# A change to a kernel

A Trainium2 kernel in raw Bass. Each change is traced through the code before it is run; then its result is given, and at the end why.

## The inputs

From the reference program:

~~~python
kernel_name = 'mk_gps_d2_gnn_r8_9a500f'
~~~

The reference program's inputs, by name, type and shape:

~~~text
x: float32 [12500, 256]
src: int32 [212500]
dst: int32 [212500]
edge_weight: float32 [212500]
L0_gnn_W: float32 [256, 256]
L0_gnn_b: float32 [256]
L0_gnn_gamma: float32 [256]
L0_gnn_beta: float32 [256]
L0_mix_Wqkv: float32 [256, 768]
L0_mix_Wout: float32 [256, 256]
L0_mix_gamma: float32 [256]
L0_ffn_router_w: float32 [8, 256]
L0_ffn_w1: float32 [8, 256, 256]
L0_ffn_b1: float32 [8, 256]
L0_ffn_w2: float32 [8, 256, 256]
L0_ffn_b2: float32 [8, 256]
L1_gnn_W: float32 [256, 256]
L1_gnn_bias: float32 [256]
L1_mix_Wq: float32 [256, 256]
L1_mix_bq: float32 [256]
L1_mix_Wk: float32 [256, 256]
L1_mix_bk: float32 [256]
L1_mix_Wv: float32 [256, 256]
L1_mix_bv: float32 [256]
L1_mix_Wo: float32 [256, 256]
L1_mix_bo: float32 [256]
L1_mix_W1: float32 [256, 1024]
L1_mix_b1: float32 [1024]
L1_mix_W2: float32 [1024, 256]
L1_mix_b2: float32 [256]
L1_mix_ln1_g: float32 [256]
L1_mix_ln1_b: float32 [256]
L1_mix_ln2_g: float32 [256]
L1_mix_ln2_b: float32 [256]
L1_ffn_W_fx: float32 [256, 512]
L1_ffn_b_fx: float32 [512]
L1_ffn_W_x: float32 [256, 512]
L1_ffn_b_x: float32 [512]
L1_ffn_W_slice: float32 [64, 64]
L1_ffn_b_slice: float32 [64]
L1_ffn_W_q: float32 [64, 64]
L1_ffn_W_k: float32 [64, 64]
L1_ffn_W_v: float32 [64, 64]
L1_ffn_W_out: float32 [512, 256]
L1_ffn_b_out: float32 [256]
L1_ffn_temperature: float32 [1, 8, 1, 1]
~~~

## The kernel

This version passes the check below. Parts that the changes do not touch are left out, as marked.

~~~python
import concourse.bass as bass
from concourse import mybir
from contextlib import ExitStack
F32 = mybir.dt.float32
I32 = mybir.dt.int32
U32 = mybir.dt.uint32
BF16 = mybir.dt.bfloat16
ALU = mybir.AluOpType
ACT = mybir.ActivationFunctionType
AX = mybir.AxisListType
P = 125
LANES = 128
SPARE_RECS = 208
TABLE_ROWS = 12544
TS = 4
D = 256
H2 = 128
STEPS = 72
GRP = 6
GRPS = STEPS // GRP
SG = 120
# ... lines 22 to 26 left out
    def sb(name, shape, dt=F32):
        return ctx.enter_context(nc.sbuf_tensor(f"{stage}_{name}", shape, dt))
# ... lines 29 to 31 left out
    def sem(name):
        used.append(nc.alloc_semaphore(f"{stage}_{name}"))
        return used[-1]
# ... lines 35 to 40 left out
def records(nc, k):
    CR, NT, ROWS = k.CR, k.NT, k.ROWS
    with ExitStack() as ctx:
        sb, pb, sem = allocators(nc, ctx, "rec")
# ... lines 45 to 142 left out
def plan(nc, k, layer):
    NT, ROWS, NS = k.NT, k.ROWS, k.NS
    NG = NS // SG
    CR = ROWS // NT
    NB = NT + 1
    with ExitStack() as ctx:
        sb, pb, sem = allocators(nc, ctx, f"plan{layer}")
# ... lines 150 to 155 left out
        before = sb("before", [NB, 1])
# ... lines 157 to 216 left out
        def _(eng):
# ... lines 218 to 227 left out
            if layer == 0:
                eng.wait_ge(before_ready, 1)
                eng.nop(nofuse=True)
                eng.indirect_dma_start(out=cut_i[:], out_offset=None, in_=k.dst_rows,
                                       in_offset=bass.IndirectOffsetOnAxis(ap=before_i[:, 0:1], axis=0))\
                   .then_inc(cut_in, 16)
            eng.wait_ge(rows_ready, 1)
            eng.nop(nofuse=True)
            for g in range(NG):
                for out, rows in fetches:
                    eng.indirect_dma_start(out=out[:, g, :], out_offset=None, in_=rows,
                                           in_offset=bass.IndirectOffsetOnAxis(ap=row_i[:, g:g + 1], axis=0))\
                       .then_inc(edges_in[g], 16)
        @block.vector
        def _(eng):
# ... lines 243 to 248 left out
            if layer == 0:
                link(eng.tensor_copy(k.lanes[:, :, :], k.lane[0:P, :].unsqueeze(2).to_broadcast([P, 128, GRP])))
            link(eng.memset(k.src_p[:, :], 0))
            link(eng.memset(k.dloc_p[:, NS:], -1.0))
            link(eng.memset(k.w_p[:, NS:], 0.0))
# ... lines 254 to 274 left out
            else:
# ... lines 276 to 280 left out
                link(eng.tensor_tensor(before[:], before[:], cut_lt[:, 0:1], ALU.subtract))
# ... lines 282 to 287 left out
            eng.tensor_tensor(jump[:, 1:2], first[:], last[:], ALU.subtract).then_inc(ends_ready, 1)
# ... lines 289 to 292 left out
            steps = ps_small[0:SG, 128:128 + 2 * NG].rearrange("p (g c) -> p g c", c=2)
            link(eng.tensor_scalar(k.tile_of[:], steps[:, :, 0], -1.0, None, ALU.add))
            link(eng.tensor_tensor(row_f[:], steps[:, :, 1], step_of[:], ALU.add))
# ... lines 296 to 301 left out
            for g in range(NG):
# ... lines 303 to 310 left out
                for n, out in enumerate((k.src_p[0:P, :], k.dloc_p, k.w_p)):
# ... lines 312 to 334 left out
                for n, tile in enumerate((src_f, dst_f, w_f)):
                    mm = eng.transpose(ps_t[0:P, n, (g % 2) * 256:(g % 2) * 256 + SG], tile[:, g % 2, :],
                                       k.ident[0:SG, 0:SG])
                mm.then_inc(turned, 1)
def degrees_and_key_max(nc, k):
    with ExitStack() as ctx:
        sb, pb, sem = allocators(nc, ctx, "deg")
        wk = sb("wk", [128, 2, D])
        lane16 = sb("lane16", [P, 128], BF16)
        neg_half = sb("neg_half", [P, TS])
        xt = sb("x_tiles", [P, TS, D])
        st = sb("stats", [P, TS, 6])
        mv = sb("mean_var", [P, TS, 2])
        ve = sb("var_eps", [P, TS])
        rs = sb("rstd_now", [P, TS])
# ... lines 350 to 356 stand in the diff
        hot_lo = sb("hot_lo", [P, k.RPS, 10], BF16)
        zeros = sb("b_zeros", [P, 40], BF16)
        ps_T = [pb(f"ps_T{n}", [128, 2, P]) for n in range(2)]
        ps_k = [pb(f"ps_k{n}", [P, D]) for n in range(2)]
        ps_deg = [pb(f"ps_deg{n}", [128, STEPS // 2, 3]) for n in range(2)]
        ps_hist = pb("ps_hist", [10, 4, 10])
# ... lines 363 to 369 stand in the diff
        rstd_ready = sem("rstd_ready")
        rstd_used = sem("rstd_used")
        mv_free = sem("mv_free")
        xn_ready = sem("xn_ready")
        T_done = sem("T_done")
        xnT_ready = sem("xnT_ready")
        k_done = sem("k_done")
        kmax_done = sem("kmax_done")
        hot_ready = sem("hot_ready")
        deg_done = sem("deg_done")
        split_steps = sem("split_steps")
        split_ready = sem("split_ready")
        deg_kept = sem("deg_kept")
        digits_ready = sem("digits_ready")
        hist_done = sem("hist_done")
        hist_zero = sem("hist_zero")
        row_kept = sem("row_kept")
        block = ctx.enter_context(nc.Block())
# ... lines 388 to 488 stand in the diff
            eng.tensor_copy(k.hist[:, :, :], ps_hist[:, :, :])
        @block.scalar
        def _(eng):
            eng.sem_inc(xnT_ready, 2)
            eng.sem_inc(row_kept, TS)
            with eng.Fori(0, k.NSUP) as i:
                for j in range(TS):
                    eng.wait_ge(T_done, i * TS + j + TS + 1)
                    eng.wait_ge(k_done, i * TS + j + 1)
                    eng.copy(xnT[:, j % 2, :, :], ps_T[j % 2][:, :, :]).then_inc(xnT_ready, 1)
                    eng.copy(k.sums[:, bass.ds(i * TS + j, 1), :].rearrange("p a d -> p (a d)"), xn[:, j, :])\
                       .then_inc(row_kept, 1)
        @block.tensor
# ... lines 502 to 517 stand in the diff
                eng.wait_ge(xn_ready, i * TS + j + 1)
                eng.wait_ge(xnT_ready, i * TS + j + 1)
                for c in range(2):
                    mm = eng.transpose(ps_T[j % 2][:, c, :], xn[:, j, c * H2:(c + 1) * H2], k.ident[0:P, 0:P])
                mm.then_inc(T_done, 1)
            def keys(i, j):
                eng.wait_ge(xnT_ready, i * TS + j + 3)
                eng.wait_ge(kmax_done, i * TS + j + 1)
                for c in range(2):
                    mm = eng.matmul(ps_k[j % 2][:, :], xnT[:, j % 2, c, :], wk[:, c, :], start=(c == 0), stop=(c == 1))
                mm.then_inc(k_done, 1)
            eng.wait_ge(w_in, 16)
            eng.wait_ge(hist_zero, 1)
# ... lines 531 to 547 stand in the diff
                                    skip_group_check=True)
                mm.then_inc(hist_done, 1)
def degree_scales(nc, k):
    NG = k.NS // SG
    with ExitStack() as ctx:
        sb, pb, sem = allocators(nc, ctx, "scale")
        deg_T = sb("deg_T", [SG, 2, 128])
        tile_hot = sb("tile_hot", [SG, NG, k.NT])
        degs = sb("degs", [k.NT, P])
        neg_half = sb("neg_half2", [k.NT, P])
        dinv_T = sb("dinv_T", [k.NT, P])
        kcol = sb("kcol", [128, 2])
        krow = sb("krow", [1, D])
        ones = sb("ones_row", [1, P])
        ps_t = [pb(f"ps_degT{n}", [SG, 128]) for n in range(2)]
        ps_deg = pb("ps_degs", [k.NT, P])
        ps_dinv = pb("ps_dinv", [P, k.NT])
        ps_k = pb("ps_kT", [128, 2, P])
# ... lines 566 to 593 left out
        def _(eng):
# ... lines 595 to 600 left out
            for q in range(4):
                ins = eng.tensor_tensor(spread[:, q, :, :],
                                        k.hist[:, q, :].unsqueeze(1).to_broadcast([10, 10, 10]),
                                        k.ident[0:10, 0:10].unsqueeze(2).to_broadcast([10, 10, 10]), ALU.mult)
# ... lines 605 to 612 left out
            link(eng.tensor_tensor(k.rank_start[:, 0, :], incl[:], total[:], ALU.subtract))
# ... lines 614 to 620 left out
            eng.tensor_reduce(kcol[:], ps_k[:, :, :], AX.X, ALU.max).then_inc(kcol_ready, 1)
# ... lines 622 to 627 left out
            eng.tensor_scalar(degs[:], ps_deg[:, :], 1.0, None, ALU.add).then_inc(degs_ready, 1)
# ... lines 629 to 640 left out
        def _(eng):
            for c in range(2):
                mm = eng.transpose(ps_k[:, c, :], k.key_max[:, c * H2:(c + 1) * H2], k.ident[0:P, 0:P])
# ... lines 644 to 655 left out
            def turn(g):
                if g >= 2:
                    eng.wait_ge(kept, g - 1)
                eng.transpose(ps_t[g % 2][:, :], k.deg_step[:, g * SG:(g + 1) * SG], k.ident[:, :]).then_inc(turned, 1)
            turn(0)
            for g in range(NG):
# ... lines 662 to 665 left out
                mm = eng.matmul(ps_deg[:, :], tile_hot[:, g, :], deg_T[:, g % 2, 0:P], start=(g == 0),
# ... lines 667 to 670 left out
def scale_rows(nc, k):
    with ExitStack() as ctx:
        sb, pb, sem = allocators(nc, ctx, "table")
        scaled = [sem(f"c_scaled{n}") for n in range(2)]
        stored = [sem(f"c_stored{i}") for i in range(k.NSUP)]
# ... lines 676 to 678 left out
        cuts = (slice(0, SG), slice(SG, P))
# ... lines 680 to 682 left out
        def _(eng):
# ... lines 684 to 686 left out
            for i in range(k.NSUP):
# ... lines 688 to 693 left out
        def _(eng):
            for i in range(0, k.NSUP, 2):
# ... lines 696 to 698 left out
            for i in range(k.NSUP):
# ... lines 700 to 702 left out
        def _(eng):
            for i in range(1, k.NSUP, 2):
# ... lines 705 to 710 left out
class Aggregation:
    RING = 3 * GRP
    RES = 3
    def __init__(self, nc, k, sb, pb, sem, table):
        self.nc, self.k, self.table = nc, k, table
        self.idx = [sb(f"idx{n}", [LANES, STEPS // 2], I32) for n in range(2)]
        self.rows = sb("gathered", [LANES, self.RING, D])
        self.lay = sb("lay", [P, 2, GRP, P])
        self.dl = sb("dloc_now", [P, STEPS + GRP])
        self.wl = sb("w_now", [P, STEPS + GRP])
# ... lines 721 to 727 left out
    def take_indices(self, i, half, first=False):
        eng, k = self.nc.scalar, self.k
        hs = STEPS // 2
        if not first:
            eng.wait_ge(self.multiplied, (i - 1) * STEPS + half * hs + hs + self.RING)
        eng.copy(self.idx[half][:], k.src_p[:, bass.ds(i * STEPS + half * hs, hs)]).then_inc(self.idx_ready, 1)
    def gather_group(self, i, half, g):
        eng = self.nc.gpsimd
        hs = STEPS // 2
        if g * GRP == half * hs:
            eng.wait_ge(self.idx_ready, i * 2 + half + 1)
            eng.nop(nofuse=True)
        eng.wait_ge(self.multiplied, i * STEPS + g * GRP + GRP)
        eng.nop(nofuse=True)
        for l in range(GRP):
            s = g * GRP + l
            eng.indirect_dma_start(
                out=self.rows[:, s % self.RING, :], out_offset=None, in_=self.table,
                in_offset=bass.IndirectOffsetOnAxis(ap=self.idx[half][:, s - half * hs:s - half * hs + 1], axis=0))\
# ... lines 747 to 750 left out
    def vector_start(self):
        self.nc.vector.sem_inc(self.added, self.RES)
    def take_local(self, i, turn, first=False):
        eng, k = self.nc.vector, self.k
        if not first:
            eng.wait_ge(self.lay_ready, i * GRPS + 1)
        eng.tensor_copy(self.dl[:], k.dloc_p[:, bass.ds(i * STEPS, STEPS + GRP)]).then_inc(self.local_ready, 1)
        eng.tensor_copy(self.wl[:], k.w_p[:, bass.ds(i * STEPS, STEPS + GRP)]).then_inc(self.local_ready, 1)
        eng.wait_ge(self.local_ready, turn * 2 + 2)
    def build(self, i, g, l):
        eng, k = self.nc.vector, self.k
        s = g * GRP + l
        if l == 0:
            eng.wait_ge(self.multiplied, i * STEPS + g * GRP + self.RING - GRP)
        ins = eng.tensor_scalar(self.lay[:, g % 2, l, :], k.lane[0:P, 0:P], self.dl[:, s:s + 1], self.wl[:, s:s + 1],
                                ALU.is_equal, ALU.mult)
        if l == GRP - 1:
            ins.then_inc(self.lay_ready, 1)
    def add(self, i, g, l):
        eng, k = self.nc.vector, self.k
# ... lines 771 to 776 left out
        eng.wait_ge(self.added, i * STEPS + s + self.RES)
        eng.wait_ge(self.multiplied, i * STEPS + s + self.RING + 1)
# ... lines 779 to 781 left out
    def tensor_start(self):
        self.nc.tensor.sem_inc(self.multiplied, self.RING)
    def multiply(self, i, g, half):
        eng = self.nc.tensor
        if half == 0:
            eng.wait_ge(self.lay_ready, i * GRPS + g + 1)
            eng.wait_ge(self.gathered[g % 3], (i * (GRPS // 3) + g // 3 + 1) * 16 * GRP)
        for l in range(half * GRP // 2, (half + 1) * GRP // 2):
            s = g * GRP + l
            eng.wait_ge(self.added, i * STEPS + s + 1)
# ... lines 792 to 795 left out
def sum_layer0(nc, k):
# ... lines 797 to 799 left out
    with ExitStack() as ctx:
        sb, pb, sem = allocators(nc, ctx, "sum0")
        agg = Aggregation(nc, k, sb, pb, sem, k.table0)
        wk = sb("wk", [128, 2, D])
        xt = sb("x_tiles", [P, TS, D])
        xn = sb("xn_tiles", [P, TS, D + 1])
# ... lines 806 to 813 left out
        hot = sb("src_hot", [P, 3, 4, 100], BF16)
# ... lines 815 to 818 left out
        ps_k = pb("ps_k", [P, D])
# ... lines 820 to 822 left out
        x_in = [sem(f"x_in{j}") for j in range(TS)]
        x_free, xn_ready, T_done, xnT_ready, k_done, kd_ready, ek_ready, ctx_done = (
            sem(n) for n in ("x_free", "xn_ready", "T_done", "xnT_ready", "k_done", "kd_ready", "ek_ready", "ctx_done"))
# ... lines 826 to 830 left out
        def _(eng):
            eng.dma_start(wk[:, :, :], k.L0_mix_Wqkv[:, D:2 * D].rearrange("(c p) n -> p c n", c=2)).then_inc(pos_out, 16)
            with eng.Fori(0, k.NSUP) as i:
                for j in range(TS):
                    eng.wait_ge(x_free, i * TS + j + 1)
                    eng.dma_start(xt[:, j, :], k.x[bass.ds(i * (P * TS) + j * P, P), :]).then_inc(x_in[j], 16)
                eng.wait_ge(rank_kept, i + 2)
                eng.dma_start(k.pos_d[:, bass.ds(i * k.RPS, k.RPS)], pos[:]).then_inc(pos_out, 16)
            eng.wait_ge(pos_out, 16 + 16 * k.NSUP)
# ... lines 840 to 847 left out
        def _(eng):
            agg.vector_start()
            eng.memset(zeros[:, :], 0.0).then_inc(zeros_ready, 1)
            eng.memset(xn[:, :, D:D + 1], 1.0).then_inc(consts, 1)
# ... lines 852 to 856 left out
            eng.sem_inc(x_free, TS)
            eng.sem_inc(kd_ready, 1)
            eng.sem_inc(rank_kept, 1)
# ... lines 860 to 876 left out
            with eng.Fori(0, k.NSUP) as i:
                agg.take_local(i, i + 1)
                source_hots(i, 0)
                for h, batches in enumerate(spans(NB4)):
                    g = h // 2
                    j, part = divmod(h, 6)
                    t = i * TS + j
                    if part == 0:
                        eng.wait_ge(x_in[j], i * 16 + 16)
                        eng.wait_ge(ctx_done, t + 1)
                        eng.tensor_scalar(xn[:, j, 0:D], xt[:, j, :], k.mean[:, bass.ds(t, 1)], k.rstd[:, bass.ds(t, 1)],
                                          ALU.subtract, ALU.mult).then_inc(xn_ready, 1)
                        eng.wait_ge(xn_ready, t + 1)
                        eng.sem_inc(x_free, 1)
# ... lines 891 to 893 left out
                    if part == 3:
                        eng.wait_ge(k_done, t + 2)
                        eng.wait_ge(ek_ready, t + 1)
                        eng.tensor_tensor(kd[:], ps_k[:, :], k.key_max[:], ALU.subtract).then_inc(kd_ready, 1)
# ... lines 898 to 908 left out
        def _(eng):
            eng.sem_inc(xnT_ready, 1)
            eng.sem_inc(ek_ready, 1)
            agg.take_indices(0, 0, first=True)
            with eng.Fori(0, k.NSUP) as i:
                for j in range(TS):
# ... lines 915 to 917 left out
                    eng.wait_ge(T_done, t + 1)
                    eng.wait_ge(k_done, t + 1)
# ... lines 920 to 926 left out
        def _(eng):
            agg.tensor_start()
            eng.sem_inc(k_done, 1)
            eng.sem_inc(ctx_done, TS)
            eng.sem_inc(rest_done, 2)
# ... lines 932 to 951 left out
            with eng.Fori(0, k.NSUP) as i:
                for h, batches in enumerate(spans(NB4)):
                    j, part = divmod(h, 6)
                    t = i * TS + j
                    agg.multiply(i, h // 2, h % 2)
                    if part == 0:
                        eng.wait_ge(xn_ready, t + 1)
# ... lines 959 to 961 left out
                        mm.then_inc(T_done, 1)
                    elif part == 2:
# ... lines 964 to 967 left out
                        mm.then_inc(k_done, 1)
# ... lines 969 to 981 left out
        sb, pb, sem = allocators(nc, ctx, f"comp{layer}")
# ... lines 983 to 1073 left out
def finish_layer0(nc, k):
# ... lines 1075 to 1078 left out
    with ExitStack() as ctx:
        sb, pb, sem = allocators(nc, ctx, "fin0")
# ... lines 1081 to 1093 left out
        xn = sb("xn", [P, TE, D])
# ... lines 1095 to 1103 left out
        xt = sb("tokens", [P, TE, D])
# ... lines 1105 to 1119 left out
        st = sb("stats", [P, 4, TE, 6])
        mv = sb("mean_var", [P, 4, TE, 2])
        ve = sb("var_eps", [P, 4, TE])
        rs = sb("rstds", [P, 4, TE])
        root = sb("roots", [P, 4, TE])
# ... lines 1125 to 1137 left out
        x_in = [sem(f"x_in{j}") for j in range(TE)]
# ... lines 1139 to 1179 left out
        def _(eng):
            def load_records(i, ring):
                eng.dma_start(rec[0:P, ring, :, :], k.rec_d[:, bass.ds(i * RPP, RPP), :]).then_inc(rec_in[ring], 16)
                eng.dma_start(pos[0:P, ring, :], k.pos_d[:, bass.ds(i * RPP, RPP)]).then_inc(rec_in[ring], 16)
# ... lines 1184 to 1188 left out
            half = "(c p) n -> p c n"
            eng.dma_start(w_gcn[:, :, :], k.L0_gnn_W.rearrange(half, c=2)).then_inc(w_in, 16)
            eng.dma_start(w_q[:, :, :], k.L0_mix_Wqkv[:, 0:D].rearrange(half, c=2)).then_inc(w_in, 16)
# ... lines 1192 to 1197 left out
            def run(i, ring, front=True, moe=True, back=True, records=True):
                f, b, n = (i + 1 if moe else i), i - 1, ring % 2
                if front:
                    for j in range(TE):
                        if moe:
                            eng.wait_ge(S.h_chain, f * 8 - 1 + j)
                        eng.dma_start(x[:, j, :], k.x[bass.ds(f * (P * TE) + j * P, P), :]).then_inc(x_in[j], 16)
                if moe and records:
                    eng.wait_ge(S.share_done, i)
                    load_records(i + 2, (ring + 2) % 4)
                if back:
                    for j in range(TE):
                        rows = bass.ds(b * (P * TE) + j * P, P)
                        eng.wait_ge(S.y_ready, b * TE + j + 1)
                        eng.dma_start(k.x2[rows, :], acc[:, 1 - n, j, :]).then_inc(out_done[j], 16)
                        eng.dma_start(k.table1[rows, :], y[:, j, :]).then_inc(out_done[j], 16)
            run(0, 0, moe=False, back=False)
            eng.dma_start(w_k[:, :, :], k.L1_mix_Wk.rearrange(half, c=2)).then_inc(out_done[0], 16)
            eng.dma_start(b2[:], k.L0_ffn_b2).then_inc(out_done[0], 16)
            eng.dma_start(b_k[:], k.L1_mix_bk.rearrange("(a n) -> a n", a=1)).then_inc(out_done[1], 16)
            eng.dma_start(w1[:, 0, :, :], k.L0_ffn_w1[0].rearrange(half, c=2)).then_inc(out_done[1], 16)
            eng.dma_start(w2[:, 0, :, :], k.L0_ffn_w2[0].rearrange(half, c=2)).then_inc(e_in, 16)
            eng.dma_start(w1[:, 1, :, :], k.L0_ffn_w1[1].rearrange(half, c=2)).then_inc(e_in, 16)
            eng.dma_start(w2[:, 1, :, :], k.L0_ffn_w2[1].rearrange(half, c=2)).then_inc(e_in, 16)
            for e in range(2, NE):
                eng.dma_start(w1[:, e, :, :], k.L0_ffn_w1[e].rearrange(half, c=2)).then_inc(e_in, 16)
                eng.dma_start(w2[:, e, :, :], k.L0_ffn_w2[e].rearrange(half, c=2)).then_inc(e_in, 16)
# ... lines 1225 to 1235 left out
        def _(eng):
# ... lines 1237 to 1240 left out
            eng.sem_inc(S.share_done, 1)
            def run(i, ring, turn):
                n = ring % 2
                eng.wait_ge(rec_in[ring], turn * 32 + 32)
                eng.nop(nofuse=True)
                for group in range(NE):
                    if not isinstance(i, int) or i > 0:
                        eng.wait_ge(S.up_done, (i - 1) * 16 + group * 2 + 1)
                        eng.nop(nofuse=True)
                    for r in range(group * RPP // NE, (group + 1) * RPP // NE):
                        eng.indirect_dma_start(
                            out=k.sorted_recs, out_offset=bass.IndirectOffsetOnAxis(ap=pos[:, ring, r:r + 1], axis=0),
                            in_=rec[:, ring, r, :], in_offset=None).then_inc(scattered[n], 16)
                    if group == 1 and (not isinstance(i, int) or i > 0):
                        eng.wait_ge(scattered[1 - n], (turn * 2 + (ring + 1) // 2) * (16 * RPP))
                        eng.sem_inc(S.share_done, 1)
# ... lines 1257 to 1261 left out
        def _(eng):
# ... lines 1263 to 1275 left out
            eng.sem_inc(S.dn_kept, 2)
# ... lines 1277 to 1309 left out
            def run(i, n, turn, front=True, moe=True, back=True, ahead=True):
                f, b = (i + 1 if moe else i), i - 1
                fn = 1 - n if moe else n
                def expert_sum(e, j):
                    at = i * 16 + e * 2 + j
                    eng.wait_ge(S.dn_done, at + 1)
# ... lines 1316 to 1320 left out
                    else:
                        eng.wait_ge(S.dn_kept, at + 1)
# ... lines 1323 to 1330 left out
                def back_rows():
                    eng.wait_ge(rs_ready[LN_X2], b + 1)
                    for j in range(TE):
# ... lines 1334 to 1336 left out
                        eng.tensor_scalar(y[:, j, :], acc[:, 1 - n, j, :], mv[:, LN_X2, j, 0:1],
                                          rs[:, LN_X2, j:j + 1], ALU.subtract, ALU.mult).then_inc(S.y_ready, 1)
# ... lines 1339 to 1345 left out
                def x_and_sums(p, j):
                    t = p * TE + j
                    eng.wait_ge(x_in[j], p * 16 + 16)
                    if not isinstance(p, int) or p > 0:
                        eng.wait_ge(S.h_chain, p * 8 - 1 + j)
                        eng.wait_ge(S.T_done, t - 1)
                    eng.tensor_scalar(xn[:, j, :], x[:, j, :], k.mean[:, bass.ds(t, 1)], k.rstd[:, bass.ds(t, 1)],
                                      ALU.subtract, ALU.mult).then_inc(S.xs_ready, 1)
# ... lines 1354 to 1427 left out
                def tokens():
                    eng.wait_ge(rs_ready[LN_X1], f + 1)
                    for j in range(TE):
                        if moe:
                            eng.wait_ge(S.xt_added, f * TE + j - 1)
                        eng.tensor_scalar(xt[:, j, :], acc[:, fn, j, :], mv[:, LN_X1, j, 0:1], rs[:, LN_X1, j:j + 1],
                                          ALU.subtract, ALU.mult).then_inc(S.xt_ready, 1)
# ... lines 1435 to 1443 left out
                def two_best():
# ... lines 1445 to 1449 left out
                    eng.tensor_tensor(gate[:, :, 0], top[:, :, 1], top[:, :, 0], ALU.subtract).then_inc(S.r_chain, 1)
# ... lines 1451 to 1556 left out
        def _(eng):
            eng.sem_inc(S.up_kept, 2)
            def run(i, n, turn, front=True, moe=True, back=True):
# ... lines 1560 to 1562 left out
                def gelu(e, c):
                    at = i * 16 + e * 2
                    if inner or i > 0 or e >= 2:
                        eng.wait_ge(S.dn_done, at - 2)
                    eng.wait_ge(S.up_done, at + c + 1)
                    eng.activation(hid[:, e % 2, c, :], ps_up[c][:, :], ACT.Gelu, bias=b1[:, c, e:e + 1])\
                       .then_inc(S.up_kept, 1)
                def keep_turned(j):
                    t = f * TE + j
                    eng.wait_ge(S.T_done, t + 1)
# ... lines 1573 to 1578 left out
                def keep_y(j):
                    t = b * TE + j
                    eng.wait_ge(S.yT_done, t + 1)
                    eng.wait_ge(S.k_done, t + 1)
                    eng.copy(yT[:, j, :, :], columns((ps_A, ps_B)[j], 2)).then_inc(S.yT_kept, 1)
                def keys(j):
                    t = b * TE + j
                    eng.wait_ge(S.k_done, t + 3)
                    eng.wait_ge(S.ctx_done, t + 1)
                    eng.wait_ge(S.key_summed, b + 1)
                    bank = (ps_C, ps_A)[j][0:P, 0:D]
                    eng.activation(kexp[:, j, :], bank, ACT.Relu, scale=-1.0).then_inc(S.k_below, 1)
                    eng.activation(krelu[:, j, :], bank, ACT.Relu).then_inc(S.k_kept, 1)
# ... lines 1592 to 1654 left out
        def _(eng):
# ... lines 1656 to 1664 left out
            def run(i, n, turn, front=True, moe=True, back=True):
                f, b = (i + 1 if moe else i), i - 1
                fn = 1 - n if moe else n
                def up(e, c):
                    at = i * 16 + e * 2 + c
# ... lines 1670 to 1717 left out
                def turn(bank, src, j):
                    for c in range(2):
                        mm = eng.transpose(columns(bank, 2)[:, c, :], src[:, j, c * H2:(c + 1) * H2], k.ident[0:P, 0:P])
                    return mm
# ... lines 1722 to 1736 left out
                def keys(j):
                    if j == 0 and front:
                        eng.wait_ge(S.q_kept, f * TE + TE)
                    elif j == 0 and moe:
                        eng.wait_ge(S.r_kept, i * TE + 1)
                    elif j == 0:
                        eng.wait_ge(S.acc_ready, i * TE)
                    eng.wait_ge(S.yT_kept, b * TE + j + 1)
                    product((ps_C, ps_A)[j], [yT[:, j, 0, :], yT[:, j, 1, :]], w_k, bias=b_k).then_inc(S.k_done, 1)
# ... lines 1746 to 1844 left out
def sum_layer1(nc, k):
    NF = k.L1_mix_W1.shape[1] // 128
    T = TS * P
    with ExitStack() as ctx:
        sb, pb, sem = allocators(nc, ctx, "sum1")
# ... lines 1850 to 1864 left out
        root = sb("roots", [P, 2, TS])
        xn = sb("xn", [P, TS, D])
# ... lines 1867 to 1873 left out
        st = sb("stats", [P, TS, 6])
        mv = sb("mean_var", [P, 2, TS, 2])
        ve = sb("var_eps", [P, 2, TS])
        rs = sb("rstds", [P, 2, TS])
        ps_A = [pb(f"ps_A{n}", [128, 512]) for n in range(2)]
        ps_C = [pb(f"ps_C{n}", [128, 512]) for n in range(2)]
        w_in, x_in, stored = (sem(n) for n in ("w_in", "x_in", "stored"))
# ... lines 1881 to 1944 left out
            def run(i, n):
                for half in range(2):
                    for g in range(half * GRPS // 2, (half + 1) * GRPS // 2):
                        agg.gather_group(i, half, g)
# ... lines 1949 to 2088 left out
            def run(i, n):
                agg.take_indices(i, 1)
                for c in range(2):
                    eng.wait_ge(S.T1_done, i * 2 + c + 1)
                    after(eng, S.up_done, i * NF)
                    eng.copy(xT[:, c, :], ps_A[c][:, 0:T]).then_inc(S.T1_kept, 1)
                for c in range(2):
                    if c == 1:
                        eng.wait_ge(S.q_below, i * 2 + 1)
                        eng.activation(low[:, 0, :], low[:, 0, :], ACT.Exp, scale=-1.0).then_inc(S.q_exp, 1)
                    eng.wait_ge(S.q_done, i * 2 + c + 1)
                    after(eng, S.attn_done, i * 2)
                    after(eng, S.phin_ready, i * 2)
                    eng.activation(low[:, c, :], ps_C[c][:, 0:T], ACT.Relu, bias=neg_bq[:, c:c + 1], scale=-1.0)\
                       .then_inc(S.q_below, 1)
                    eng.activation(phi[:, c, :], ps_C[c][:, 0:T], ACT.Relu, bias=bq[:, c:c + 1]).then_inc(S.q_kept, 1)
                eng.wait_ge(S.q_below, i * 2 + 2)
                eng.activation(low[:, 1, :], low[:, 1, :], ACT.Exp, scale=-1.0).then_inc(S.q_exp, 1)
                agg.take_indices(i + 1, 0)
                for c in range(2):
                    eng.wait_ge(S.T2_done, i * 2 + c + 1)
                    eng.wait_ge(S.q_done, i * 2 + 2)
                    eng.activation(xT[:, c, :], ps_A[c][:, 0:T], ACT.Identity, bias=beta_T[:, c:c + 1]).then_inc(S.T2_kept, 1)
                for u in range(NF):
                    eng.wait_ge(S.up_done, i * NF + u + 1)
                    after(eng, S.dn_done, i * NF + u - 1)
                    eng.activation(hid[:, u % 2, :], ps_C[u % 2][:, 0:T], ACT.Relu, bias=b1[:, u:u + 1])\
                       .then_inc(S.up_kept, 1)
# ... lines 2117 to 2120 left out
            def turn(src, ready, count, done):
                eng.wait_ge(ready, count)
                for c in range(2):
                    for j in range(TS):
                        mm = eng.transpose(ps_A[c][:, j * P:(j + 1) * P], src[:, j, c * H2:(c + 1) * H2],
                                           k.ident[0:P, 0:P])
                    mm.then_inc(done, 1)
# ... lines 2128 to 2179 left out
            def run(i, n):
                y = y_of[n]
                for h in range(2 * GRPS):
                    agg.multiply(i, h // 2, h % 2)
                    if h == 1 and isinstance(i, int):
                        eng.wait_ge(w_in, 12 * 16)
                        eng.wait_ge(S.consts, 12)
                        eng.wait_ge(S.rows_ready, 2)
                    if h == 0:
                        after(eng, S.ff_added, i * 2)
                        turn(xn, x_in, i * 16 + 16, S.T1_done)
                    elif h == 1 or h == 2:
                        queries(i, h - 1)
                    elif h == 5:
                        denominators(i)
                    elif h == 6:
                        spread(i, 0)
                        spread(i, 1)
                    elif h == 7 or h == 8:
                        attention(i, h - 7)
                    elif h == 13:
                        turn(y, S.y1_steps, i * 5 + 5, S.T2_done)
                    elif 14 <= h < 15 + NF:
                        if h - 14 < NF:
                            up(i, h - 14)
                        if h > 14:
                            down(i, h - 15)
# ... lines 2207 to 2210 left out
        sb, pb, sem = allocators(nc, ctx, "prep")
# ... lines 2212 to 2296 left out
def slice_weights(nc, k):
# ... lines 2298 to 2300 left out
    with ExitStack() as ctx:
        sb, pb, sem = allocators(nc, ctx, "slices")
# ... lines 2303 to 2307 left out
        xn = sb("xn", [P, 4, TE, D + 1])
# ... lines 2309 to 2311 left out
        st = sb("stats", [P, TE, 6])
        mv = sb("mean_var", [P, 2, TE, 2])
        ve = sb("var_eps", [P, TE])
        rs = sb("rstds", [P, 2, TE])
# ... lines 2316 to 2321 left out
        x_in, x_out, w_out = ([sem(f"{name}{n}") for n in range(2)] for name in ("x_in", "x_out", "w_out"))
# ... lines 2323 to 2360 left out
            def run(i, n, turn, gcn=True, weigh=True):
                if gcn:
                    eng.wait_ge(S.x3_ready, i + 1)
                    eng.nop(nofuse=True)
                    for cut in cuts:
                        eng.dma_start(tiled(k.x3[rows_of(i), :], cut), x3[cut, n, :, :]).then_inc(x_out[n], 16)
                    if not isinstance(i, int):
                        load(i + 1, 1 - n, turn + n)
                    elif i + 1 < NP:
                        load(i + 1, 1 - n, (i + 1) // 2)
                if weigh:
                    eng.wait_ge(S.sw_ready, i * TE)
                    eng.nop(nofuse=True)
                    for cut in cuts:
                        eng.dma_start(tiled(k.sw[rows_of(i - 1), :], cut), sw[cut, 1 - n, :, :]).then_inc(w_out[1 - n], 16)
# ... lines 2376 to 2395 left out
            def run(i, n, ring, turn, gcn=True, weigh=True, sum_=True):
                if gcn:
                    eng.wait_ge(S.mv_ready, i + 1)
                    eng.nop(nofuse=True)
                    eng.tensor_scalar(ve[:], mv[:, n, :, 1], LN_EPS, None, ALU.add).then_inc(S.rs_steps, 1)
                    eng.wait_ge(S.rs_steps, i + 1)
                    after(eng, S.xn_ready, (i - 1) * TE)
                    eng.nop(nofuse=True)
                    eng.tensor_tensor(rs[:, n, :], ve[:], neg_half[:], ALU.pow).then_inc(S.rs_ready, 1)
# ... lines 2405 to 2476 left out
            def run(i, n, ring, turn, gcn=True, weigh=True, sum_=True):
                p, b = i - 1, 1 - n
                if weigh:
                    eng.wait_ge(S.Tx_done, p + 1)
                    after(eng, S.l_done, p * TE)
                    eng.copy(xT[:, :, :, :], ps_T[:, :, :, :]).then_inc(S.Tx_kept, 1)
                if gcn and not (isinstance(i, int) and i == NP - 1):
                    take_sums(i + 1)
                if weigh:
                    for j in range(TE):
                        eng.wait_ge(S.l_less, p * TE + j + 1)
                        eng.activation(sw[:, b, j, :], sw[:, b, j, :], ACT.Exp).then_inc(S.e_done, 1)
# ... lines 2489 to 2536 left out
def slice_attention(nc, k):
    G = 64
    with ExitStack() as ctx:
        sb, pb, sem = allocators(nc, ctx, "sattn")
# ... lines 2541 to 2546 left out
        norm = sb("norm_row", [1, 4 * 128])
        scale = sb("scale", [128, 4])
        tok, tokT, qT, kT, v, at, atT, oT = (sb(n, [128, 4, 128]) for n in
# ... lines 2550 to 2554 left out
        w_in, cleared, masked, T_done, n_done, scale_steps, kept, mm_done = (
# ... lines 2556 to 2676 left out
def write_out(nc, k):
    TE = 2
    NP = k.NT // TE
    with ExitStack() as ctx:
        sb, pb, sem = allocators(nc, ctx, "out")
# ... lines 2682 to 2710 left out
            def run(i, n, turn):
                after(eng, turned, (i - 3) * TE)
                eng.nop(nofuse=True)
                after(eng, added, i - 3)
                eng.nop(nofuse=True)
                for cut in cuts:
                    eng.dma_start(sw[cut, n, :, :], tiled(k.sw[rows_of(i), :], cut)).then_inc(in_[n], 16)
                for cut in cuts:
                    eng.dma_start(x3[cut, n, :, :], tiled(k.x3[rows_of(i), :], cut)).then_inc(in_[n], 16)
# ... lines 2720 to 2722 left out
            def run(i, n, turn):
                eng.wait_ge(added, i + 1)
                for cut in cuts:
                    eng.dma_start(tiled(k.out[rows_of(i), :], cut), res[cut, n % 2, :, :]).then_inc(out_[n % 2], 16)
# ... lines 2727 to 2729 left out
        def keep(eng, copy, i, n, j):
            eng.wait_ge(turned, i * TE + j + 1)
            after(eng, done, i - 1)
            copy(swT[:, n % 2, j, :, :], ps_T[n % 2][j][:, :, :]).then_inc(kept[j], 1)
# ... lines 2734 to 2739 left out
            def run(i, n, turn):
                keep(eng, eng.tensor_copy, i, n, 1)
                eng.wait_ge(in_[n], turn * 64 + 64)
                eng.tensor_tensor(x3[:, n, :, :], x3[:, n, :, :], bo[:].unsqueeze(1).to_broadcast([P, TE, D]),
                                  ALU.add).then_inc(biased, 1)
                eng.wait_ge(biased, i + 1)
                eng.wait_ge(done, i + 1)
                after(eng, out_[n % 2], (turn * 2 + n // 2) * 32)
                eng.tensor_tensor(res[:, n % 2, :, :], ps_o[n % 2][:, :, :], x3[:, n, :, :], ALU.add).then_inc(added, 1)
# ... lines 2749 to 2766 left out
            def run(i, n, turn):
                turn_(i, n, turn)
                if not isinstance(i, int) or i > 0:
                    product(i - 1, 1 - n % 2)
# ... lines 2771 to 2782 left out
    k.N, k.NT, k.NSUP, k.ROWS = N, N // P, N // (P * TS), E // P
# ... lines 2784 to 2789 left out
        sb, pb, sem = allocators(nc, ctx, "all")
        k.ident = sb("ident", [128, 128])
        k.lane = sb("lane", [128, 128])
        k.mean, k.rstd, k.dinv = (sb(n, [P, k.NT]) for n in ("mean", "rstd", "dinv"))
# ... lines 2794 to 2816 left out
                k.lanes = sb("lanes", [P, 128, GRP], BF16)
# ... lines 2818 to 2850 left out
    k.w_p = sb("w_p", [P, k.NS + GRP])
# ... lines 2852 to 2875 left out
~~~

## The check

Each version is built for the chip and then run in the instruction-level simulator with its race detector on. The run must end, and the outputs must be finite and agree with the reference within bounds. A version can fail by a data race, a semaphore race, a deadlock, NaN or inf, wrong values, a read of memory that it has not written, or a refusal by the build. The simulator fills memory that was never written with NaN and refuses most reads of bytes that still belong to an earlier tile.

## Change 1, to the kernel above

~~~diff
--- before.py
+++ after.py
@@ -350,7 +350,7 @@
         xn = sb("xn_tiles", [P, TS, D])
         xnT = sb("xnT", [128, 2, 2, P])
         kmax = sb("kmax_rows", [P, D])
-        hot = sb("hot", [P, 2, 128, GRP], BF16)
+        hot = sb("hot", [P, 4, 128, GRP], BF16)
         ws = sb("w_split", [P, STEPS, 3], BF16)
         wr = sb("w_rest", [P, 2, STEPS])
         hot_hi = sb("hot_hi", [P, k.RPS, 10], BF16)
@@ -363,7 +363,6 @@
         w_in = sem("wk_in")
         x_in = [sem(f"x_in{j}") for j in range(TS)]
         consts = sem("b_consts")
-        x_free = sem("x_free")
         stats = sem("b_stats")
         aggr = sem("b_aggr")
         rstd_steps = sem("rstd_steps")
@@ -388,101 +387,133 @@
         @block.sync
         def _(eng):
             eng.dma_start(wk[:, :, :], k.L0_mix_Wqkv[:, D:2 * D].rearrange("(c p) n -> p c n", c=2)).then_inc(w_in, 16)
-            with eng.Fori(0, k.NSUP) as i:
+            for j in range(TS):
+                eng.dma_start(xt[:, j, :], k.x[j * P:(j + 1) * P, :]).then_inc(x_in[j], 16)
+            with eng.Fori(0, k.NSUP - 1) as i:
                 for j in range(TS):
-                    eng.wait_ge(x_free, i * TS + j + 1)
-                    eng.dma_start(xt[:, j, :], k.x[bass.ds(i * (P * TS) + j * P, P), :]).then_inc(x_in[j], 16)
+                    eng.wait_ge(xn_ready, i * TS + j + 1)
+                    eng.dma_start(xt[:, j, :], k.x[bass.ds(i * (P * TS) + (TS + j) * P, P), :]).then_inc(x_in[j], 16)
         @block.gpsimd
         def _(eng):
             eng.memset(neg_half[:], -0.5).then_inc(consts, 1)
             eng.sem_inc(mv_free, 1)
             eng.wait_ge(consts, 2)
-            with eng.Fori(0, k.NSUP) as i:
-                eng.wait_ge(deg_done, i * GRPS + 2)
+            def split(n, half):
+                if not isinstance(n, int):
+                    eng.wait_ge(deg_done, (n - 1) * GRPS + (half + 1) * (GRPS // 2) + 4)
+                    eng.nop(nofuse=True)
+                part = slice(half * (STEPS // 2), (half + 1) * (STEPS // 2))
+                at = n * 8 + half * 4
+                w = k.w_p[:, bass.ds(n * STEPS + half * (STEPS // 2), STEPS // 2)]
+                eng.tensor_copy(ws[:, part, 0], w).then_inc(split_steps, 1)
+                eng.wait_ge(split_steps, at + 1)
                 eng.nop(nofuse=True)
-                w = k.w_p[:, bass.ds(i * STEPS, STEPS)]
-                eng.tensor_copy(ws[:, :, 0], w).then_inc(split_steps, 1)
-                eng.wait_ge(split_steps, i * 4 + 1)
+                eng.tensor_tensor(wr[:, 0, part], w, ws[:, part, 0], ALU.subtract).then_inc(split_steps, 1)
+                eng.wait_ge(split_steps, at + 2)
                 eng.nop(nofuse=True)
-                eng.tensor_tensor(wr[:, 0, :], w, ws[:, :, 0], ALU.subtract).then_inc(split_steps, 1)
-                eng.wait_ge(split_steps, i * 4 + 2)
+                eng.tensor_copy(ws[:, part, 1], wr[:, 0, part]).then_inc(split_steps, 1)
+                eng.wait_ge(split_steps, at + 3)
                 eng.nop(nofuse=True)
-                eng.tensor_copy(ws[:, :, 1], wr[:, 0, :]).then_inc(split_steps, 1)
-                eng.wait_ge(split_steps, i * 4 + 3)
+                eng.tensor_tensor(wr[:, 1, part], wr[:, 0, part], ws[:, part, 1], ALU.subtract).then_inc(split_steps, 1)
+                eng.wait_ge(split_steps, at + 4)
                 eng.nop(nofuse=True)
-                eng.tensor_tensor(wr[:, 1, :], wr[:, 0, :], ws[:, :, 1], ALU.subtract).then_inc(split_steps, 1)
-                eng.wait_ge(split_steps, i * 4 + 4)
-                eng.nop(nofuse=True)
-                eng.tensor_copy(ws[:, :, 2], wr[:, 1, :]).then_inc(split_ready, 1)
-                eng.wait_ge(aggr, i + 1)
+                eng.tensor_copy(ws[:, part, 2], wr[:, 1, part]).then_inc(split_ready, 1)
+            def roots(n):
+                eng.wait_ge(aggr, n + 1)
                 eng.nop(nofuse=True)
                 eng.tensor_scalar(ve[:], mv[:, :, 1], LN_EPS, None, ALU.add).then_inc(rstd_steps, 1)
-                eng.wait_ge(rstd_steps, i + 1)
-                eng.wait_ge(rstd_used, i + 1)
+                eng.wait_ge(rstd_steps, n + 1)
+                eng.wait_ge(rstd_used, n + 1)
                 eng.nop(nofuse=True)
                 eng.tensor_tensor(rs[:], ve[:], neg_half[:], ALU.pow).then_inc(rstd_ready, 1)
-                eng.tensor_copy(k.mean[:, bass.ds(i * TS, TS)], mv[:, :, 0])
-                eng.wait_ge(rstd_ready, i + 1)
+                eng.tensor_copy(k.mean[:, bass.ds(n * TS, TS)], mv[:, :, 0])
+                eng.wait_ge(rstd_ready, n + 1)
                 eng.nop(nofuse=True)
-                eng.tensor_copy(k.rstd[:, bass.ds(i * TS, TS)], rs[:]).then_inc(mv_free, 1)
+                eng.tensor_copy(k.rstd[:, bass.ds(n * TS, TS)], rs[:]).then_inc(mv_free, 1)
+            def ahead(n):
+                split(n, 0)
+                roots(n)
+                split(n, 1)
+            ahead(0)
+            with eng.Fori(1, k.NSUP - 1) as n:
+                ahead(n)
         @block.vector
         def _(eng):
             eng.tensor_copy(lane16[:], k.lane[0:P, :]).then_inc(consts, 1)
             eng.memset(zeros[:], 0.0).then_inc(hist_zero, 1)
             eng.memset(kmax[:], -3.0e38).then_inc(kmax_done, 2)
-            eng.sem_inc(x_free, TS)
             eng.sem_inc(rstd_used, 1)
             eng.sem_inc(deg_kept, 2)
             eng.wait_ge(consts, 2)
             def one_hots(i, g):
                 eng.wait_ge(deg_done, i * GRPS + g + 1)
                 steps = k.dloc_p[:, bass.ds(i * STEPS + g * GRP, GRP)]
-                eng.tensor_tensor(hot[:, g % 2, :, :], k.lanes[:, :, :], steps.unsqueeze(1).to_broadcast([P, 128, GRP]),
+                eng.tensor_tensor(hot[:, g % 4, :, :], k.lanes[:, :, :], steps.unsqueeze(1).to_broadcast([P, 128, GRP]),
                                   ALU.is_equal).then_inc(hot_ready, 1)
             def keep(i, half):
-                eng.wait_ge(deg_done, i * GRPS + (half + 1) * (GRPS // 2) + 2)
+                eng.wait_ge(deg_done, i * GRPS + (half + 1) * (GRPS // 2) + 4)
                 eng.tensor_reduce(k.deg_step[:, bass.ds(i * STEPS + half * (STEPS // 2), STEPS // 2)],
                                   ps_deg[half][:, :, :], AX.X, ALU.add).then_inc(deg_kept, 1)
-            with eng.Fori(0, k.NSUP) as i:
+            def norm_stats(n):
                 for j in range(TS):
-                    eng.wait_ge(x_in[j], i * 16 + 16)
+                    eng.wait_ge(x_in[j], n * 16 + 16)
                     eng.bn_stats(st[:, j, :], xt[:, j, :]).then_inc(stats, 1)
-                eng.wait_ge(stats, i * TS + TS)
-                eng.wait_ge(mv_free, i + 1)
+            def norm_sums(n):
+                eng.wait_ge(stats, n * TS + TS)
+                eng.wait_ge(mv_free, n + 1)
                 eng.nop(nofuse=True)
                 for j in range(TS):
                     ins = eng.bn_aggr(mv[:, j, :], st[:, j, :])
                 ins.then_inc(aggr, 1)
-                one_hots(i, 0)
-                one_hots(i, 1)
+            def norm(i, j):
+                if j == 0:
+                    eng.wait_ge(rstd_ready, i + 1)
+                eng.wait_ge(T_done, i * TS + j + 1)
+                eng.wait_ge(row_kept, i * TS + j + 1)
+                eng.tensor_scalar(xn[:, j, :], xt[:, j, :], mv[:, j, 0:1], rs[:, j:j + 1],
+                                  ALU.subtract, ALU.mult).then_inc(xn_ready, 1)
+            def digits(i):
                 eng.wait_ge(hist_done, i + 1)
                 for hot_d, digit in ((hot_hi, k.digit_hi), (hot_lo, k.digit_lo)):
                     eng.tensor_tensor(hot_d[:, :, :],
                                       lane16[:, 0:10].unsqueeze(1).to_broadcast([P, k.RPS, 10]),
                                       digit[:, bass.ds(i * k.RPS, k.RPS)].unsqueeze(2).to_broadcast([P, k.RPS, 10]),
                                       ALU.is_equal).then_inc(digits_ready, 1)
+            def most(i, j):
+                eng.wait_ge(k_done, i * TS + j + 3)
+                eng.wait_ge(kmax_done, i * TS + j + 2)
+                eng.tensor_tensor(kmax[:], kmax[:], ps_k[j % 2][:, :], ALU.max).then_inc(kmax_done, 1)
+            def run(i, more=True):
                 for j in range(TS):
-                    if j == 0:
-                        eng.wait_ge(rstd_ready, i + 1)
-                    eng.wait_ge(T_done, i * TS + j + 1)
-                    eng.wait_ge(row_kept, i * TS + j + 1)
-                    ins = eng.tensor_scalar(xn[:, j, :], xt[:, j, :], mv[:, j, 0:1], rs[:, j:j + 1],
-                                            ALU.subtract, ALU.mult)
-                    ins.then_inc(xn_ready, 1)
-                    eng.wait_ge(xn_ready, i * TS + j + 1)
-                    eng.sem_inc(x_free, 1)
-                eng.sem_inc(rstd_used, 1)
-                for j in range(TS):
-                    one_hots(i, 2 + 2 * j)
-                    one_hots(i, 3 + 2 * j)
-                    eng.wait_ge(k_done, i * TS + j + 3)
-                    eng.wait_ge(kmax_done, i * TS + j + 2)
-                    eng.tensor_tensor(kmax[:], kmax[:], ps_k[j % 2][:, :], ALU.max).then_inc(kmax_done, 1)
-                    if j == 2:
-                        keep(i, 0)
+                    norm(i, j)
+                    if j == TS - 1:
+                        eng.wait_ge(xn_ready, i * TS + TS)
+                        eng.sem_inc(rstd_used, 1)
+                    one_hots(i, j)
+                most(i, 0)
+                one_hots(i, 4)
+                one_hots(i, 5)
+                most(i, 1)
+                one_hots(i, 6)
+                one_hots(i, 7)
+                digits(i)
+                most(i, 2)
+                one_hots(i, 8)
+                if more:
+                    norm_stats(i + 1)
+                most(i, 3)
+                keep(i, 0)
+                one_hots(i, 9)
+                if more:
+                    norm_sums(i + 1)
                 one_hots(i, 10)
                 one_hots(i, 11)
                 keep(i, 1)
+            norm_stats(0)
+            norm_sums(0)
+            with eng.Fori(0, k.NSUP - 1) as i:
+                run(i)
+            run(k.NSUP - 1, more=False)
             eng.wait_ge(kmax_done, 2 + TS * k.NSUP)
             eng.tensor_copy(k.key_max[:], kmax[:])
             eng.wait_ge(hist_done, 1 + k.NSUP)
@@ -502,16 +533,16 @@
         def _(eng):
             eng.sem_inc(T_done, TS)
             eng.sem_inc(k_done, 2)
-            eng.sem_inc(deg_done, 2)
+            eng.sem_inc(deg_done, 4)
             def degrees(i, g):
-                if g == 0:
-                    eng.wait_ge(split_ready, i + 1)
+                if g % (GRPS // 2) == 0:
+                    eng.wait_ge(split_ready, i * 2 + g // (GRPS // 2) + 1)
                 eng.wait_ge(hot_ready, i * GRPS + g + 1)
                 if g % (GRPS // 2) == 0:
                     eng.wait_ge(deg_kept, i * 2 + g // (GRPS // 2) + 1)
                 half, at = divmod(g * GRP, STEPS // 2)
                 for l in range(GRP):
-                    mm = eng.matmul(ps_deg[half][:, at + l, :], hot[:, g % 2, :, l], ws[:, g * GRP + l, :],
+                    mm = eng.matmul(ps_deg[half][:, at + l, :], hot[:, g % 4, :, l], ws[:, g * GRP + l, :],
                                     start=True, stop=True)
                 mm.then_inc(deg_done, 1)
             def turn(i, j):
@@ -531,17 +562,23 @@
             eng.matmul(ps_hist[:, :, :], zeros[:, 0:10], zeros[:], start=True, stop=False,
                        skip_group_check=True).then_inc(hist_done, 1)
             with eng.Fori(0, k.NSUP) as i:
+                turn(i, 0)
                 degrees(i, 0)
+                turn(i, 1)
+                keys(i, 0)
                 degrees(i, 1)
-                turn(i, 0)
-                for j in range(TS):
-                    if j + 1 < TS:
-                        turn(i, j + 1)
-                    keys(i, j)
-                    degrees(i, 2 + 2 * j)
-                    degrees(i, 3 + 2 * j)
-                degrees(i, 10)
-                degrees(i, 11)
+                turn(i, 2)
+                degrees(i, 2)
+                keys(i, 1)
+                degrees(i, 3)
+                turn(i, 3)
+                degrees(i, 4)
+                keys(i, 2)
+                degrees(i, 5)
+                degrees(i, 6)
+                keys(i, 3)
+                for g in range(7, GRPS):
+                    degrees(i, g)
                 eng.wait_ge(digits_ready, i * 2 + 2)
                 for r in range(k.RPS):
                     mm = eng.matmul(ps_hist[:, r % 4, :], hot_hi[:, r, :], hot_lo[:, r, :], start=False, stop=False,
~~~

### Trace

1. The hunks in order:
 - `hot` grows from 2 to 4 slots, 3072 bytes more per partition.
 - `x_free` goes.
 - Sync: four loads of `xt` first, then a loop of NSUP-1 trips gated by `xn_ready`.
 - GpSimd: `split(n, half)` and `roots(n)`, with `ahead(0)` and then `Fori(1, k.NSUP - 1)`. Touches `ws`, `wr`, `split_steps`, `split_ready`, `ve`, `rs`.
 - Vector: new order in `run`, statistics one trip ahead, `hot[:, g % 4]`.
 - Tensor: `deg_done` seeded with 4, two `split_ready` waits per trip, new interleaving of `turn`, `keys`, `degrees`.

2. The `hot` slots. `one_hots(i, g)` waits `deg_done >= 12i + g + 1`. The seed is 4, so `4 + 12i + k >= 12i + g + 1` means k >= g-3, which is groups 0..g-4 of this trip. Slot `g % 4` was last read by group g-4. At g=0 of trip 1 the wait is 13, so nine groups of trip 0 are done, and group 8 used slot 0. Since 12 is a multiple of 4, slots line up across trips. `degrees` waits `hot_ready >= 12i + g + 1`. Closed in both directions.

3. The `deg_done` readers that had to follow the seed. `keep(i, half)` now adds 4: for half 0 it waits 12i+10, so groups 0..5 are done before `ps_deg[0]` is read, while groups 6..11 write `ps_deg[1]`. `degrees(i, 0)` waits `deg_kept >= 2i+1`; with the seed 2 this is `keep(i-1, 0)` done. For g=6 it waits 2i+2, which is `keep(i-1, 1)`. These close the bank on reuse.

4. `ws` and `wr` by halves. For trip n, `split(n, 0)` waits `(n-1)*12 + 10`, which is groups 0..5 of trip n-1; those read exactly steps 0..35. `split(n, 1)` waits `(n-1)*12 + 16`, all twelve. Trip 0 needs no wait. `at = n*8 + half*4`: n=0 gives 0 and 4, n=1 gives 8 and 12, and each split makes four increments, so every chain wait names its own producer. The last copy raises `split_ready`; Tensor waits `2i+1` before group 0 and `2i+2` before group 6. The next write to `wr[:, 1, part]` follows Tensor's use of `ws`, which followed that last copy. The Trainium skill's GPSIMD page says consecutive Pool instructions do not order the cores; here every chained read has a wait, and each core touches its own partitions.

5. `xt` without `x_free`. Can a load overwrite a tile still being read? Load i+1 of tile j waits `xn_ready >= 4i+j+1`, raised by `norm(i, j)` itself, the last reader. The earlier reader `bn_stats` is completed through `wait_ge(stats, ...)` before `bn_aggr`, which precedes `rs`. Load trips are i=0..NSUP-2, and rows `i*500 + (4+j)*125` reach the last superblock exactly. `norm_stats(i+1)` waits `x_in[j] >= 16(i+1)+16`, all 16 increments of that load and of its predecessors. The next load on `x_in[j]` cannot be in flight by then. No two loads share it at once.

6. `mv`, `st`, `rs`, `ve`. `norm_sums(i+1)` waits `mv_free >= i+2`: seed 1 plus `roots(0..i)`. The Vector reads of `mv` by `norm(i, 3)` ended at `wait_ge(xn_ready, i * TS + TS)`. `norm_stats(i+1)` rewrites `st` after `bn_aggr` of trip i: `rstd_ready` at the head of `run(i)` implies `aggr`. `roots(n)` waits `rstd_used >= n+1`, seed 1 plus n completed norm groups, so `rs` is free of Vector's reads. `ve` is rewritten after `rstd_ready` of the trip before. All ordered.

7. `xn`, `ps_T`, `xnT`, `ps_k`. `norm(i, j)` waits `T_done >= 4i+j+1` (seed 4: turn j of trip i-1) and `row_kept` likewise. `turn(i, j)` waits `xnT_ready >= 4i+j+1`, seed 2, so the copy out of the same `ps_T[j % 2]` is done. `keys(i, j)` waits the copy of j and `kmax_done >= 4i+j+1`, so the max two keys back has read `ps_k[j % 2]`. Reordering leaves these counts monotone, because j still rises in each stream.

8. Does the new interleaving form a cycle? Tensor runs turn0, d0, turn1, keys0, d1, turn2, d2, keys1, d3, turn3, d4, keys2, d5, d6, keys3, d7..d11.
 - Vector reaches `most(i, 0)` having made xn0..3 and hots 0..3, which lets Tensor pass keys0.
 - Hot 4 needs d0 and hot 5 needs d1; neither needs more.
 - `most(i, 1)` needs keys1: hot 2 and copies 0 and 1, present.
 - Hots 6 and 7 need d2 and d3.
 - `most(i, 2)` needs keys2, behind d4, whose hot is issued.
 - Hot 8 needs d4.
 - `most(i, 3)` needs keys3, behind d6: hot 6 issued, `split_ready` 2i+2 from `split(i, 1)`, `deg_kept` 2i+2 from the previous trip.
 - `keep(i, 0)` needs d5, then hot 9 frees d9.
 `norm_stats(i+1)` depends only on loads released by this trip's `xn_ready`. Digits wait the previous histogram. No cycle in a middle trip.

9. GpSimd against Vector. `roots(n)` needs `aggr >= n+1`, made by `norm_sums(n)` inside `run(n-1)`. `split(n, 1)` comes after `roots(n)` and before d6 of trip n, and needs only trip n-1 degrees. On trip 0, `norm_sums(0)` stands before the loop. No wait points forward.

10. The trip counts. Vector does `Fori(0, k.NSUP - 1)` and then `run(k.NSUP - 1)`: NSUP trips. GpSimd does `ahead(0)` and then `Fori(1, k.NSUP - 1)`. If the second argument is a count, n runs 1..NSUP-1 and all is served. If it is an exclusive end, n stops at NSUP-2 and `norm(NSUP-1, 0)` waits `rstd_ready >= NSUP` for ever. Every other printed `Fori` starts at 0, where the two readings agree, so no printed line settles this. The Trainium skill does not say. This stays open as the one risk.

11. Space and operands. 3072 bytes is small and the total cannot be formed from the printed lines. The sliced operands `ws[:, part, 0]` and `w` are both [125, 36] in SBUF, legal for GpSimd. `bass.ds` with an integer start already appears through `take_indices(0, 0, first=True)`.

12. Weighing. The riskiest new access is the early rewrite of `ws` halves while Tensor still multiplies, closed by `eng.wait_ge(deg_done, (n - 1) * GRPS + (half + 1) * (GRPS // 2) + 4)`. Buffers, banks and counters close. The only way found to fail is a hang if `Fori` reads its second argument as an end, which the printed code does not show. The forecast is a pass, held with reserve for that loop.

Verdict before the run: it passes the check (chance of passing: 66 in 100).

### Result

The version deadlocked.

~~~text
DeadlockException: Deadlock detected!
simulate(): machine quiescent with 5 timeline(s) still parked — deadlock:
  The program has branches, so an instruction said to be still to come may never run.
  Core 0: DVE is stuck at I-1105 (EventSemaphore, just before kernel.py:473): deg_rstd_ready (Sem109) is 24 and must be >= 25. Everything found on this core that adds to it has run; PL I-812 (TensorTensor, kernel.py:428) is the last in program order.
  Core 0: ACT is stuck at I-1180 (RegisterAlu, just before kernel.py:529): deg_T_done (Sem113) is 100 and must be >= 101. PE I-1254 (Matmult, kernel.py:552) adds 1 on each pass of its loop, and PE is stuck in that loop at I-1252; 3 more instructions would add to it.
  Core 0: PL is stuck at I-1498 (EventSemaphore, just before kernel.py:37): barrier_Pool_Activation_PE_DVE_SP_gather (Sem96) is 1 and must be >= 4. DVE I-1493 (Drain, just after kernel.py:520) would add 1, but comes 36 instructions after I-1105, where DVE is stuck; 102 more instructions would add to it.
  Core 0: SP is stuck at I-1496 (EventSemaphore): barrier_Pool_Activation_PE_DVE_SP_release (Sem97) is 0 and must be >= 1. PL I-1499 (EventSemaphore, just before kernel.py:37) would add 4, but comes 1 instruction after I-1498, where PL is stuck; 25 more instructions would add to it.
  Core 0: PE is stuck at I-1252 (EventSemaphore, just before kernel.py:552): deg_xn_ready (Sem112) is 96 and must be >= 97. DVE I-1106 (TensorScalarPtr, kernel.py:473) would add 1, but comes 1 instruction after I-1105, where DVE is stuck; 3 more instructions would add to it.
~~~

## Trying a fix

Step 10 found this fault: the second argument is an exclusive end. DVE needs `rstd_ready` at 25, for trip 24 of 25; PL stopped at 24, one `roots` short in `Fori(1, k.NSUP - 1)`. The PE wait, `xn_ready` 96 against 97, follows. The end must be `k.NSUP`.

~~~diff
--- before.py
+++ after.py
@@ -436,5 +436,5 @@
                 split(n, 1)
             ahead(0)
-            with eng.Fori(1, k.NSUP - 1) as n:
+            with eng.Fori(1, k.NSUP) as n:
                 ahead(n)
         @block.vector
~~~

GpSimd now serves n = 1 to 24 after `ahead(0)`, so `rstd_ready` reaches 25 and `split_ready` 50, the counts that the last trip asks for. `aggr` reaches 25 through `norm_sums(24)` in the last looped `run`, so `roots(24)` is served. The other loops start at 0 and keep their counts, and no space is added. The remaining risk is a fault in the last trip or in later stages, which the deadlock hid. Chance of passing: 90 in 100.

The patched version passed the check.

The pass confirms the end bound `k.NSUP` and shows no second fault in the last trip or the later stages. The patched version was not run on a chip. The patch cures the fault: it supplies the missing `ahead(24)`, adds no wait and gives up nothing of the change. The other printed loops start at 0 and need no mending.

## Why change 1 failed

The second argument of `Fori` is an exclusive end, so a loop that peels off only its first trip and starts at 1, with the absolute trip number as its variable, keeps the full end. The rule follows from the counts of the deadlock and from the run of the patched version. Before the change every engine here ran `Fori(0, k.NSUP)`, so each wait had its trip.

The same missing trip would also have left `split_ready` at 48, where `degrees(24, 0)` needs 49.

A chip would hang too: the Trainium skill's page on debugging hangs lists unsatisfiable semaphore waits as a cause, and nothing else raises `rstd_ready`.

The trace in hindsight. Step 10 found the place and the exact consequence, "`norm(NSUP-1, 0)` waits `rstd_ready >= NSUP` for ever", but left the meaning of the second argument open. Step 12 then forecast a pass on that open point. Its "Buffers, banks and counters close" was false: `rstd_ready` and `split_ready` each lack their producers for the last trip, which the patched version supplies.

Step 9 did not hold for the last trip: "No wait points forward" assumed that a `roots` call exists for every trip. It never matched the last `rstd_ready` wait with a GpSimd trip. Step 8 walked a middle trip and left "`split_ready` 2i+2 from `split(i, 1)`" unchecked for i = NSUP-1.

The printed code pointed to the bound. The loop variable is used as the absolute trip number (`n * STEPS`, `aggr, n + 1`), so the first argument is a start value and the second most naturally the end. `run(k.NSUP - 1, more=False)` needs an `ahead(k.NSUP - 1)`, and an end of `k.NSUP - 1` excludes it. The other printed `Fori` calls start at 0 and do not separate the readings, so knowledge of the loop call was needed to be certain.

To carry over. When a loop that shares semaphores with other engines is peeled at its front or its back, list the first and last index each engine serves, and check that the last wait on each shared semaphore has a producer trip. With a non-zero loop start, settle whether the second bound is an end or a count before forecasting.
